# A change to a kernel

A Trainium2 kernel in Tile for eight cores. Each change is traced through the code before it is run; then its result is given, and at the end why.

## The inputs

From the reference program:

~~~python
kernel_name = 'mk_audio_tower_d1_tok_audfeat1024_r4_31e672'
~~~

The reference program's inputs, by name, type and shape, before any split over the cores:

~~~text
x: bfloat16 [32, 375, 80]
L0_tok_W1: bfloat16 [640, 256]
L0_tok_b1: bfloat16 [256]
L0_tok_W2: bfloat16 [256, 256]
L0_tok_b2: bfloat16 [256]
L0_tok_gamma: bfloat16 [256]
L0_tok_beta: bfloat16 [256]
L0_attn_kernel: bfloat16 [3, 16, 256, 64]
L0_attn_WO: bfloat16 [1, 1024, 256]
L0_ffn_shared_up: bfloat16 [1, 256, 1024]
L0_ffn_shared_down: bfloat16 [1, 1024, 256]
L0_ffn_routed_up: bfloat16 [8, 256, 1024]
L0_ffn_routed_down: bfloat16 [8, 1024, 256]
L0_ffn_router_w: bfloat16 [256, 8]
~~~

## The kernel

This version passes the check below. Parts that the changes do not touch are left out, as marked.

~~~python
from contextlib import ExitStack
import concourse.bass as bass
import concourse.tile as tile
from concourse import mybir
BF = mybir.dt.bfloat16
F32 = mybir.dt.float32
ACT = mybir.ActivationFunctionType
ALU = mybir.AluOpType
AX = mybir.AxisListType
B, S, H, D = 4, 93, 16, 64
T = B * S
NO = 11
NB = 8 + NO
POOL_COPIES = (0, 1, 2, 5, 8)
SCATTER_AT = {6: (0,), 7: (1,), 8: (2,), 9: (3,), 11: (4,), 13: (5,), 15: (6,), 17: (7,), 19: (8,)}
COPY_AT = {6: (3,), 7: (4,), 9: (6, 5), 11: (8,), 12: (7,), 13: (9,), 15: (10,)}
NS = NB * 64
F16 = mybir.dt.float16
I32 = mybir.dt.int32
TT = 124
EPS = 1e-5
GROUPS = [list(range(8))]
def input_shard_spec():
    return {"x": (("core_a", "core_b", "hbm"), None, None)}
LIMIT = 40.0
def sync_dep(tc, inst, on, kind=mybir.DependencyClass.Sync):
    tc.add_manual_dep(inst.ins, on.ins.name, mybir.DependencyInfo(kind, mybir.DependencyReason.DATA), reason="order")
def kernel(tc, ins, outs):
# ... lines 29 to 33 left out
    ):
        es = ExitStack()
        ep = es.enter_context(tc.sbuf_pool(name="e", bufs=1))
        x = ins["x"]
        xs = ep.tile([94, B, 320], BF, name="xs")
        nc.vector.memset(xs[64:94, :, 240:320], 0.0)
        nc.sync.dma_start(out=xs[0:93, :, :], in_=x[:, 0:372, :].rearrange("b (j f) d -> j b (f d)", f=4))
        CH = [(0, 107), (107, 107), (214, 106)]
        w1 = ep.tile([107, 3, 2, 256], BF, name="w1")
        W1 = ins["L0_tok_W1"].rearrange("(h r) n -> r h n", h=2)
        vec = ep.tile([4, 256], BF, name="vec")
        w2 = ep.tile([128, 2, 256], BF, name="w2")
        for c, (o, n) in enumerate(CH):
            nc.sync.dma_start(out=w1[0:n, c, :, :], in_=W1[o:o + n])
        nc.scalar.dma_start(out=xs[93:94, :, 0:240], in_=x[:, 372:375, :].rearrange("b f d -> b (f d)").unsqueeze(0))
        for i, nm in enumerate(["L0_tok_b1", "L0_tok_b2", "L0_tok_gamma", "L0_tok_beta"]):
            nc.scalar.dma_start(out=vec[i:i + 1, :], in_=ins[nm].rearrange("(a p) -> a p", a=1))
        nc.scalar.dma_start(out=w2[:], in_=ins["L0_tok_W2"].rearrange("(k p) n -> p k n", p=128))
        nc.scalar.preload_act_table_set("natural_log_exp_and_others")
        wqk = ep.tile([128, 2, 2, 1024], BF, name="wqk")
        wqkv = ep.tile([128, 3, 16, 2, 64], BF, name="wqkv")
        wo = wp.tile([128, 8, 256], BF, name="wo")
        rw = wp.tile([128, 2, 8], BF, name="rw")
        up0 = wp.tile([128, 2, 1024], BF, name="up0")
        dn0 = wp.tile([128, 8, 256], BF, name="dn0")
        wr = wp.tile([128, 8, 4096], BF, name="wr")
        for i in range(3):
            nc.sync.dma_start(out=wqkv[:, i].rearrange("p h k d -> p h (k d)"),
                              in_=ins["L0_attn_kernel"][i].rearrange("h (p k) d -> p h (k d)", k=2))
        def late_loads(after):
            wov = ins["L0_attn_WO"][0].rearrange("(d p two) m -> two d p m", two=2, p=8)
            ds = [nc.sync.dma_start(out=wo[t * 64:(t + 1) * 64, :, :], in_=wov[t]) for t in range(2)]
            ds.append(nc.sync.dma_start(out=rw[:], in_=ins["L0_ffn_router_w"].rearrange("(k p) e -> p k e", p=128)))
            for e in range(9):
                us = ins["L0_ffn_shared_up"][0] if e == 0 else ins["L0_ffn_routed_up"][e - 1]
                dd = ins["L0_ffn_shared_down"][0] if e == 0 else ins["L0_ffn_routed_down"][e - 1]
                ds.append(nc.sync.dma_start(out=up0[:] if e == 0 else wr[:, e - 1, 0:2048].rearrange("p (k f) -> p k f", k=2),
                                            in_=us.rearrange("(k p) f -> p k f", p=128)))
                ds.append(nc.sync.dma_start(out=dn0[:] if e == 0 else wr[:, e - 1, 2048:4096].rearrange("p (k m) -> p k m", k=8),
                                            in_=dd.rearrange("(k p) m -> p k m", p=128)))
            for d in ds:
                sync_dep(tc, d, after)
        identf = wp.tile([128, 128], F32, name="identf")
# ... lines 77 to 79 left out
        ident = wp.tile([128, 128], BF, name="ident")
        nc.vector.tensor_copy(ident[:], identf[:])
        ones = wp.tile([128, 128], BF, name="ones")
        nc.vector.memset(ones[:], 1.0)
        onesm = wp.tile([128, 128], BF, name="onesm")
        nc.vector.memset(onesm[:], 1.0 / 256)
        onesf = wp.tile([128, 1], F32, name="onesf")
        nc.vector.memset(onesf[:], 1.0)
        onesff = wp.tile([128, 128], F32, name="onesff")
        nc.vector.memset(onesff[:], 1.0)
        mhalf = wp.tile([128, 2], F32, name="mhalf")
        nc.vector.memset(mhalf[:], -0.5)
        epsc = wp.tile([128, 1], F32, name="epsc")
        nc.vector.memset(epsc[:], EPS)
        seli = wp.tile([32, 4], I32, name="seli")
        nc.gpsimd.iota(seli[:], [[-1, 4]], base=4, channel_multiplier=1)
        sel = wp.tile([32, 4], F32, name="sel")
        nc.vector.tensor_scalar(out=seli[:], in0=seli[:], scalar1=3, scalar2=None, op0=ALU.bitwise_and)
        nc.vector.tensor_scalar(out=sel[:], in0=seli[:], scalar1=0.0, scalar2=0.125, op0=ALU.is_equal, op1=ALU.mult)
        iotaS = wp.tile([128, NS], F16, name="iotaS")
        io8 = wp.tile([128, 8], F32, name="io8")
        io64 = wp.tile([128, 5], F32, name="io64")
        iob = wp.tile([1, NO], F32, name="iob")
        tri = wp.tile([128, 128], BF, name="tri")
        v = ep.tile([93, B, 16, 65], BF, name="v")
        def more_constants():
            nc.gpsimd.memset(v[:, :, :, 64:65], 1.0)
            nc.gpsimd.iota(iotaS[:], [[1, NS]], base=0, channel_multiplier=0, allow_small_or_imprecise_dtypes=True)
            nc.gpsimd.iota(io8[:], [[1, 8]], base=0, channel_multiplier=0, allow_small_or_imprecise_dtypes=True)
            nc.gpsimd.iota(io64[:], [[64, 5]], base=64, channel_multiplier=0, allow_small_or_imprecise_dtypes=True)
            nc.gpsimd.iota(iob[:], [[1, NO]], base=0, channel_multiplier=0, allow_small_or_imprecise_dtypes=True)
            nc.gpsimd.memset(tri[:], 1.0)
            nc.gpsimd.affine_select(out=tri[:], in_=tri[:], compare_op=ALU.is_gt, fill=0.0, base=0,
                                    pattern=[[1, 128]], channel_multiplier=-1)
        more_constants()
        wsq = ep.tile([128, 2], F32, name="wsq")
        junk = ep.tile([128, 2048], BF, name="junk")
        xT = ep.tile([107, 3, B, 94], BF, name="xT")
        hT = ep.tile([128, 2, T], F32, name="hT")
        hhi = sp.tile([128, 2, T], BF, name="hhi")
        hlo = sp.tile([128, 2, T], BF, name="hlo")
        xn = sp.tile([128, 2, T], BF, name="xn")
        with tc.psum_pool(name="p1", bufs=1) as pp:
            pwm = pp.tile([128, 128], F32, name="pwm")
            def warm(n, after=None):
                for _ in range(n):
                    mm = nc.tensor.matmul(pwm[:], ones[:], ones[:], start=True, stop=True)
                    if after is not None:
                        sync_dep(tc, mm, after)
            warm(34)
            for c, (o, n) in enumerate(CH):
                pt = pp.tile([107, B, 94], BF, name="pt", bufs=2)
# ... lines 132 to 134 left out
            pv = pp.tile([128, 4, 4], BF, name="pv", tag="sm")
# ... lines 136 to 138 left out
            vecT = sp.tile([128, 4, 4], F32, name="vecT")
            nc.vector.tensor_copy(vecT[:], pv[:])
            h1f = ep.tile([128, 2, T], F32, name="h1f")
            h1h = ep.tile([128, 2, T], BF, name="h1h")
            h1l = ep.tile([128, 2, T], BF, name="h1l")
            for m in range(2):
                ph = pp.tile([128, T], F32, name="ph", bufs=2)
# ... lines 146 to 155 left out
            h2 = ep.tile([128, 2, T], F32, name="h2")
            st6 = ep.tile([128, 2, 6], F32, name="st6")
            mv = ep.tile([128, 2, 2], F32, name="mv")
            msm = ep.tile([128, 2], F32, name="msm")
            phs = [pp.tile([128, T], F32, name="ph", bufs=2) for m in range(2)]
# ... lines 161 to 172 left out
            ps4 = pp.tile([4, 128], F32, name="ps4", tag="sm")
            nc.tensor.transpose(ps4[:], mv[:].rearrange("p a b -> p (a b)"), identf[:])
            mine = ep.tile([4, 128], F32, name="mine")
            mi = nc.vector.tensor_copy(mine[:], ps4[:])
            every = ep.tile([32, 128], F32, name="every")
# ... lines 178 to 188 left out
            pg = pp.tile([128, 2, 2], F32, name="pg", tag="sm")
            nc.tensor.matmul(pg[:].rearrange("p a b -> p (a b)"), every[:], sel[:], start=True, stop=True)
            g = ep.tile([128, 2, 2], F32, name="g")
            gi = nc.vector.tensor_copy(g[:], pg[:])
            late_loads(gi)
            warm(30, after=gi)
            var = ep.tile([128, 2], F32, name="var")
            ab = ep.tile([128, 2, 2], F32, name="ab")
# ... lines 197 to 203 left out
            hsq = ep.tile([128, 2, T], BF, name="hsq")
            for m in range(2):
                nc.vector.tensor_scalar(out=hhi[:, m, :], in0=h2[:, m, :], scalar1=ab[:, 0, m:m + 1], scalar2=ab[:, 1, m:m + 1],
                                        op0=ALU.mult, op1=ALU.add)
                nc.scalar.activation(hsq[:, m, :], h2[:, m, :], ACT.Square, scale=ab[:, 0, m:m + 1], bias=ab[:, 1, m:m + 1])
            for m in range(2):
                nc.vector.tensor_scalar(out=hT[:, m, :], in0=h2[:, m, :], scalar1=ab[:, 0, m:m + 1], scalar2=ab[:, 1, m:m + 1],
                                        op0=ALU.mult, op1=ALU.add)
                nc.gpsimd.tensor_tensor(hlo[:, m, :], hT[:, m, :], hhi[:, m, :], ALU.subtract)
            pm = pp.tile([128, T], F32, name="pm")
            pq = pp.tile([128, T], F32, name="pq")
# ... lines 215 to 219 left out
            msq = ep.tile([128, T], F32, name="msq")
            rstd = ep.tile([128, T], F32, name="rstd")
            rstdb = ep.tile([128, T], BF, name="rstdb")
            nc.scalar.activation(msq[:], pm[:], ACT.Square)
            nc.vector.tensor_tensor(rstd[:], pq[:], msq[:], ALU.subtract)
            nc.scalar.activation(rstd[:], rstd[:], ACT.Ln, bias=epsc[:])
            nc.scalar.activation(rstdb[:], rstd[:], ACT.Exp, scale=-0.5)
            cen = ep.tile([128, 2, T], BF, name="cen")
            for m in range(2):
                nc.vector.tensor_tensor(cen[:, m, :], hT[:, m, :], pm[:], ALU.subtract)
            for m in range(2):
                nc.vector.tensor_tensor(xn[:, m, :], cen[:, m, :], rstdb[:], ALU.mult)
        flag = sp.tile([1, 1], I32, name="flag")
        acc = sp.tile([128, 3, 256], F32, name="acc")
        ob = sp.tile([128, 3, 256], BF, name="ob")
        xfb = sp.tile([128, 3, 256], BF, name="xfb")
        xTh = sp.tile([128, 2, T], BF, name="xTh")
        lg = sp.tile([124, 3, 8], F32, name="lg")
        m8 = sp.tile([124, 3, 8], F32, name="m8")
        ix = sp.tile([124, 3, 8], mybir.dt.uint32, name="ix")
        def attn_tiles():
            return (ep.tile([128, 2, 8, T], BF, name="qk"), ep.tile([93, B, 1024], BF, name="an"), ep.tile([128, 8, T], BF, name="attnT"),
                    ep.tile([128, 3, 256], F32, name="xf"), ep.tile([128, 2, T], BF, name="xTl"))
        qk, an, attnT, xf, xTl = attn_tiles()
        with tc.psum_pool(name="p2", bufs=1) as pp:
            def attn_pv(b, q, pT):
                for hv in range(2):
                    po = pp.tile([93, 2, 2, 65], F32, name="po", tag="A", bufs=3)
                    for j in range(2):
                        for par in range(2):
                            jj = q * 4 + hv * 2 + j
                            nc.tensor.matmul(po[:, j, par, :], pT[:, par, hv * 2 + j, :], v[:, b, jj * 2 + par, :], start=True, stop=True)
                    rc = ep.tile([93, 4], F32, name="rc", bufs=2)
                    pf = po[:].rearrange("p a b c -> p (a b) c")
                    nc.vector.reciprocal(rc[:], pf[:, :, 64])
                    h0 = q * 8 + hv * 4
                    nc.vector.tensor_tensor(an[:, b, h0 * 64:h0 * 64 + 256].rearrange("p (h d) -> p h d", d=64), pf[:, :, 0:64],
                                            rc[:].unsqueeze(2).broadcast_to([93, 4, 64]), ALU.mult)
            def attn_tr(b):
                pt = pp.tile([128, 8, 94], BF, name="pt", tag="x", bufs=1)
                for p in range(8):
                    nc.tensor.transpose(pt[:, p, 0:93], an[:, b, p * 128:(p + 1) * 128], ident[0:93, 0:93])
                nc.scalar.copy(attnT[:, :, b * S:(b + 1) * S], pt[:, :, 0:93])
            def ln2_a(t):
                ts = slice(t * TT, (t + 1) * TT)
                ph = pp.tile([124, 256], F32, name="ph", tag="A", bufs=3)
                for p in range(8):
                    nc.tensor.matmul(ph[:], attnT[:, p, ts], wo[:, p, :], start=p == 0, stop=False)
                for src in (hhi, hlo):
                    for m in range(2):
                        nc.tensor.matmul(ph[:, m:256:2], src[:, m, ts], ident[:], start=False, stop=src is hlo and m == 1)
                s6 = ep.tile([124, 6], F32, name="s6", bufs=2)
                m2 = ep.tile([124, 2], F32, name="m2", bufs=2)
                r2 = ep.tile([124, 1], F32, name="r2", bufs=2)
                nc.vector.bn_stats(s6[:], ph[:])
                nc.vector.bn_aggr(m2[:], s6[:])
                nc.scalar.copy(acc[0:124, t, :], ph[:])
                nc.vector.tensor_scalar(out=r2[:], in0=m2[:, 1:2], scalar1=EPS, scalar2=None, op0=ALU.add)
                nc.gpsimd.tensor_tensor(r2[:], r2[:], mhalf[0:124, 0:1], ALU.pow)
                nc.vector.tensor_scalar(out=xf[0:124, t, :], in0=ph[:], scalar1=m2[:, 0:1], scalar2=r2[:],
                                        op0=ALU.subtract, op1=ALU.mult)
                nc.gpsimd.tensor_tensor(acc[0:124, t, :], acc[0:124, t, :], xf[0:124, t, :], ALU.add)
            def ln2_b(t):
                ts = slice(t * TT, (t + 1) * TT)
                px = pp.tile([128, 2, TT], F32, name="px", tag="x", bufs=1)
                for k in range(2):
                    nc.tensor.transpose(px[:, k, :], xf[0:124, t, k * 128:(k + 1) * 128], identf[0:124, 0:124])
                nc.scalar.copy(xTh[:, :, ts], px[:])
                nc.vector.tensor_tensor(xTl[:, :, ts], px[:], xTh[:, :, ts], ALU.subtract)
                nc.scalar.copy(xfb[0:124, t, :], xf[0:124, t, :])
                pl = pp.tile([124, 8], F32, name="pl", tag="A", bufs=3)
                i = 0
                for src in (xTh, xTl):
                    for k in range(2):
                        nc.tensor.matmul(pl[:], src[:, k, ts], rw[:, k, :], start=i == 0, stop=i == 3)
                        i += 1
                nc.vector.tensor_copy(lg[:, t, :], pl[:])
                nc.vector.max(m8[:, t, :], lg[:, t, :])
                nc.vector.max_index(ix[:, t, :], m8[:, t, :], lg[:, t, :])
            def project_qk():
                for j in range(8):
                    for i in range(2):
                        pq = pp.tile([128, T], F32, name="pq", tag="A", bufs=3)
                        for k in range(2):
                            nc.tensor.matmul(pq[:], wqk[:, i, k, j * 128:(j + 1) * 128], xn[:, k, :], start=k == 0, stop=k == 1)
                        (nc.vector.tensor_copy if i else nc.scalar.copy)(qk[:, i, j, :], pq[:])
            project_qk()
            def v_half(b, j):
                pq = pp.tile([93, 512], F32, name="pvv", tag="A", bufs=3)
                for k in range(2):
                    nc.tensor.matmul(pq[:], xn[:, k, b * S:(b + 1) * S], wqkv[:, 2, 8 * j:8 * j + 8, k, :], start=k == 0, stop=k == 1)
                (nc.vector.tensor_copy if j else nc.scalar.copy)(v[:, b, 8 * j:8 * j + 8, 0:64], pq[:].rearrange("p (h d) -> p h d", d=64))
            lastexp = [None]
            scl = ep.tile([128, 1], F32, name="scl")
            def scores(b, q):
                bs = slice(b * S, (b + 1) * S)
                ps = pp.tile([93, 2, 512], F32, name="ps", bufs=2)
                for j in range(4):
                    for par in range(2):
                        rs = slice(par * 64, par * 64 + 64)
                        nc.tensor.matmul(ps[:, par, j * 93:j * 93 + 93], qk[rs, 1, q * 4 + j, bs], qk[rs, 0, q * 4 + j, bs],
                                         start=True, stop=True)
                pT = ep.tile([93, 2, 4, 93], BF, name="pT", bufs=3)
                lastexp[0] = nc.scalar.activation(pT[:].rearrange("p a b c -> p a (b c)"), ps[:, :, 0:372], ACT.Exp, scale=scl[0:93, :])
                return pT
            pw = pp.tile([128, 2], F32, name="pw", tag="x", bufs=1)
            nc.tensor.matmul(pw[:], onesff[:], wsq[:], start=True, stop=True)
            nrm = ep.tile([128, 2], F32, name="nrm")
# ... lines 328 to 334 left out
            for i in range(8):
# ... lines 336 to 340 left out
                if i == 7:
                    ln2_a(0)
                if i >= 1:
# ... lines 344 to 346 left out
            attn_pv(3, 1, pTs.pop(7))
            ln2_a(1)
            attn_tr(3)
            ln2_b(0)
            ln2_a(2)
            ln2_b(1)
            ln2_b(2)
        es.close()
        ep = es.enter_context(tc.sbuf_pool(name="f", bufs=1))
        nc.gpsimd.memset(ob[96:128, :, :], 0.0)
        with tc.psum_pool(name="p4", bufs=1) as pp:
            es2 = ExitStack()
            ET = mybir.EngineType
            es2.enter_context(tc.manual_schedule(engines={ET.PE, ET.Activation, ET.DVE, ET.Pool}))
            gs = ep.tile([128, 8, T], BF, name="gs")
            def shared_up(f):
                pu = pp.tile([128, 512], F32, name="pu", tag="u", bufs=2)
                for k in range(2):
                    nc.tensor.matmul(pu[:, 0:T], up0[:, k, f * 128:(f + 1) * 128], xTh[:, k, :], start=k == 0, stop=k == 1)
                nc.scalar.activation(gs[:, f, :], pu[:, 0:T], ACT.Gelu)
            for f in range(4):
                shared_up(f)
            ixf = ep.tile([124, 3, 2], F32, name="ixf")
            nc.vector.tensor_copy(ixf[:], ix[:, :, 0:2])
            oh = ep.tile([124, 3, 2, 8], F32, name="oh")
            nc.vector.tensor_tensor(oh[:], io8[0:124, :].unsqueeze(1).unsqueeze(1).broadcast_to([124, 3, 2, 8]),
                                    ixf[:].unsqueeze(3).broadcast_to([124, 3, 2, 8]), ALU.is_equal)
            mk = ep.tile([124, 3, 8], BF, name="mk")
            nc.vector.tensor_tensor(mk[:], oh[:, :, 0, :], oh[:, :, 1, :], ALU.add)
            pc = pp.tile([128, 8], F32, name="pc", tag="d", bufs=2)
            for t in range(3):
                nc.tensor.matmul(pc[:], ones[0:124, :], mk[:, t, :], start=t == 0, stop=t == 2)
            pq = pp.tile([124, 3, 8], F32, name="pq", tag="d", bufs=2)
# ... lines 380 to 385 left out
            cmp = ep.tile([128, 8, 5], F32, name="cmp")
            nc.vector.tensor_tensor(cmp[:], pc[:].unsqueeze(2).broadcast_to([128, 8, 5]),
                                    io64[:].unsqueeze(1).broadcast_to([128, 8, 5]), ALU.is_gt)
            nb = ep.tile([128, 8], F32, name="nb")
            nc.vector.tensor_reduce(nb[:], cmp[:], AX.X, ALU.add)
            en = ep.tile([128, 8], F32, name="en")
            nc.vector.tensor_tensor_scan(en[:], onesf[:].broadcast_to([128, 8]), nb[:], 0.0, ALU.mult, ALU.add)
            st = ep.tile([128, 8], F32, name="st")
            nc.vector.tensor_tensor(st[:], en[:], nb[:], ALU.subtract)
            nc.vector.tensor_tensor(st[:], st[:], io8[:], ALU.subtract)
            nc.vector.tensor_scalar(out=st[:], in0=st[:], scalar1=64.0, scalar2=448.0, op0=ALU.mult, op1=ALU.add)
            sb = ep.tile([124, 3, 8], F32, name="sb")
            nc.vector.scalar_tensor_tensor(out=sb[:], in0=pq[:], scalar=64.0,
                                           in1=st[0:124, :].unsqueeze(1).broadcast_to([124, 3, 8]), op0=ALU.is_ge, op1=ALU.mult)
            nc.vector.tensor_tensor(sb[:], sb[:], pq[:], ALU.add)
            nc.vector.scalar_tensor_tensor(out=sb[:], in0=io8[0:124, :].unsqueeze(1).broadcast_to([124, 3, 8]), scalar=64.0,
                                           in1=sb[:], op0=ALU.mult, op1=ALU.add)
            nc.vector.tensor_tensor(oh[:], oh[:], sb[:].unsqueeze(2).broadcast_to([124, 3, 2, 8]), ALU.mult)
            sl = ep.tile([124, 3, 2], F32, name="sl")
            nc.vector.tensor_reduce(sl[:], oh[:], AX.X, ALU.add)
            pa = [pp.tile([124, 256], F32, name=f"pa{t}", tag="o", bufs=3) for t in range(3)]
# ... lines 407 to 409 left out
            G = ep.tile([124, 3, NS], BF, name="G")
            xg = ep.tile([128, 2, NS], BF, name="xg")
            HALF = [(0, 512, 512), (512, 704, 352)]
            def one_hot(o, n):
                for t in range(3):
                    ga = ep.tile([124, 704], BF, name="ga", bufs=2)
                    gb = ep.tile([124, 704], BF, name="gb", bufs=2)
                    nc.vector.tensor_scalar(out=ga[:, 0:n], in0=iotaS[0:124, o:o + n], scalar1=sl[:, t, 0:1], scalar2=None, op0=ALU.is_equal)
                    nc.vector.tensor_scalar(out=gb[:, 0:n], in0=iotaS[0:124, o:o + n], scalar1=sl[:, t, 1:2], scalar2=None, op0=ALU.is_equal)
                    nc.vector.tensor_tensor(G[:, t, o:o + n], ga[:, 0:n], gb[:, 0:n], ALU.add)
            def gather(o, n, w):
                for oc in range(o, o + n, w):
                    for m in range(2):
                        pg = pp.tile([128, 512], F32, name="pg", tag="d", bufs=2)
                        for t in range(3):
                            nc.tensor.matmul(pg[:, 0:w], xfb[0:124, t, m * 128:(m + 1) * 128], G[:, t, oc:oc + w], start=t == 0, stop=t == 2)
                        (nc.vector.tensor_copy if m else nc.scalar.copy)(xg[:, m, oc:oc + w], pg[:, 0:w])
            one_hot(*HALF[0][0:2])
            ce = ep.tile([1, NO, 8], F32, name="ce")
            nc.vector.tensor_tensor(ce[:], iob[:].unsqueeze(2).broadcast_to([1, NO, 8]),
                                    en[0:1, :].unsqueeze(1).broadcast_to([1, NO, 8]), ALU.is_ge)
            be = ep.tile([1, NO], F32, name="be")
            nc.vector.tensor_reduce(be[:], ce[:], AX.X, ALU.add)
            bi = ep.tile([1, NO], I32, name="bi")
            nc.vector.tensor_scalar(out=bi[:], in0=be[:], scalar1=7.0, scalar2=None, op0=ALU.min)
            gather(*HALF[0])
            ex = ep.tile([124, 3, 8], F32, name="ex")
            dn_ = ep.tile([124, 3, 8], F32, name="dn_")
            sm = ep.tile([124, 3], F32, name="sm")
            gt = ep.tile([124, 3, 2], F32, name="gt")
            nc.vector.tensor_tensor(ex[:], m8[:], m8[:, :, 0:1].broadcast_to([124, 3, 8]), ALU.subtract)
            nc.scalar.activation(ex[:], ex[:], ACT.Tanh, scale=0.5)
            one_hot(*HALF[1][0:2])
            nc.vector.tensor_scalar(out=dn_[:], in0=ex[:], scalar1=-1.0, scalar2=1.0, op0=ALU.mult, op1=ALU.add)
            nc.vector.reciprocal(dn_[:], dn_[:])
            nc.vector.scalar_tensor_tensor(out=ex[:], in0=ex[:], scalar=1.0, in1=dn_[:], op0=ALU.add, op1=ALU.mult)
            nc.vector.tensor_reduce(sm[:], ex[:], AX.X, ALU.add)
            nc.vector.reciprocal(sm[:], sm[:])
            nc.vector.tensor_tensor(gt[:], ex[:, :, 0:2], sm[:].unsqueeze(2).broadcast_to([124, 3, 2]), ALU.mult)
            dl = ep.tile([124, 3, 2], F32, name="dl")
            ab2 = ep.tile([124, 3, 2], F32, name="ab2")
            nc.vector.tensor_tensor(dl[:, :, 0], sl[:, :, 1], sl[:, :, 0], ALU.subtract)
            nc.vector.tensor_tensor(dl[:, :, 1], gt[:, :, 1], gt[:, :, 0], ALU.subtract)
            nc.vector.reciprocal(dl[:, :, 0], dl[:, :, 0])
            nc.vector.tensor_tensor(ab2[:, :, 0], dl[:, :, 0], dl[:, :, 1], ALU.mult)
            nc.vector.tensor_tensor(ab2[:, :, 1], ab2[:, :, 0], sl[:, :, 0], ALU.mult)
            nc.vector.tensor_tensor(ab2[:, :, 1], gt[:, :, 0], ab2[:, :, 1], ALU.subtract)
            Gg = ep.tile([124, 3, NS], BF, name="Gg")
            def gate_lines(i):
                o, n, _ = HALF[i // 3]
                t = i % 3
                li = ep.tile([124, 704], BF, name="li", bufs=2)
                nc.scalar.activation(li[:, 0:n], iotaS[0:124, o:o + n], ACT.Identity, scale=ab2[:, t, 0:1], bias=ab2[:, t, 1:2])
                nc.vector.tensor_tensor(Gg[:, t, o:o + n], li[:, 0:n], G[:, t, o:o + n], ALU.mult)
            wbs = {}
            def copy_weights(o):
                onp = o in POOL_COPIES
                et, eng = (ET.Pool, nc.gpsimd) if onp else (ET.DVE, nc.vector)
                wc = ep.tile([128, 4096], BF, name="wcp" if onp else "wcv", bufs=3)
                _, (ev,) = nc.values_load_multi_w_load_instructions(
                    bi[0:1, o:o + 1], engines=[et], min_val=0, max_val=7,
                    skip_runtime_bounds_check_because="the value was clamped to 7 and counts from 0")
                eng.tensor_copy(wc[:], wr[:, ev, :])
                wbs[o] = wc
            g1s, yTs = {}, {}
            def weights(b):
                return wr[:, b, :] if b < 8 else wbs[b - 8][:]
            def block_up(b):
                wb = weights(b)
                pu = pp.tile([128, 8, 64], F32, name="pub", tag="u", bufs=2)
                for f in range(8):
                    for k in range(2):
                        nc.tensor.matmul(pu[:, f, :], wb[:, k * 1024 + f * 128:k * 1024 + (f + 1) * 128], xg[:, k, b * 64:b * 64 + 64],
                                         start=k == 0, stop=k == 1)
                g1s[b] = ep.tile([128, 8, 64], BF, name="g1", bufs=3)
                nc.scalar.activation(g1s[b][:], pu[:], ACT.Gelu)
            def block_down(b):
                wb = weights(b)
                pd = pp.tile([128, 2, 64], F32, name="pd", tag="d", bufs=2)
                for m in range(2):
                    for f in range(8):
                        nc.tensor.matmul(pd[:, m, :], wb[:, 2048 + f * 256 + m * 128:2048 + f * 256 + (m + 1) * 128], g1s[b][:, f, :],
                                         start=f == 0, stop=f == 7)
                if b % 2 == 0:
                    yTs[b // 2] = ep.tile([128, 2, 128], BF, name="yT", bufs=3)
                nc.vector.tensor_copy(yTs[b // 2][:, :, b % 2 * 64:b % 2 * 64 + 64], pd[:])
            def scatter(i):
                n = min(128, NS - i * 128)
                pt = pp.tile([128, 5, 128], BF, name="pt", tag="x", bufs=1)
                for t in range(3):
                    nc.tensor.transpose(pt[0:n, t, 0:TT], Gg[:, t, i * 128:i * 128 + n], ident[0:124, 0:124])
                for m in range(2):
                    nc.tensor.transpose(pt[0:n, 3 + m, :], yTs[i][:, m, 0:n], ident[:])
                ST = ep.tile([128, 3, TT], BF, name="ST", bufs=3)
                nc.scalar.copy(ST[0:n], pt[0:n, 0:3, 0:TT])
                y = ep.tile([128, 2, 128], BF, name="y", bufs=3)
                nc.vector.tensor_copy(y[0:n], pt[0:n, 3:5, :])
                return ST, y
            def combine(i, STy):
                ST, y = STy
                n = min(128, NS - i * 128)
                for t in range(3):
                    nc.tensor.matmul(pa[t][:], ST[0:n, t, :], y[0:n].rearrange("p a b -> p (a b)"), start=False, stop=i == 9)
# ... lines 513 to 515 left out
            for b in range(NB + 1):
                if b < NB:
                    block_up(b)
                if b == 2:
                    gather(*HALF[1])
                if b >= 1:
                    block_down(b - 1)
                for i in list(ys):
# ... lines 524 to 526 left out
                if 3 <= b < 9:
                    gate_lines(b - 3)
# ... lines 529 to 537 left out
        with tc.If(fl > 0):
            ep = es.enter_context(tc.sbuf_pool(name="z", bufs=1))
            with tc.psum_pool(name="pz", bufs=1) as pp:
                wqk = ep.tile([128, 2, 2, 1024], BF, name="wqk")
                wqkv = ep.tile([128, 3, 16, 2, 64], BF, name="wqkv")
                v = ep.tile([93, B, 16, 65], BF, name="v")
# ... lines 544 to 552 left out
                for b in range(B):
# ... lines 554 to 556 left out
                    for q in range(2):
                        ps = pp.tile([93, 2, 512], F32, name="ps", bufs=2)
                        mx = ep.tile([93, 2, 4], F32, name="mx")
                        pe = ep.tile([93, 2, 4, 93], BF, name="pe")
# ... lines 561 to 571 left out
                        pt = pp.tile([93, 8, 94], BF, name="fpt", tag="x", bufs=1)
                        pT = ep.tile([93, 2, 4, 93], BF, name="pT", bufs=2)
# ... lines 574 to 580 left out
                for t in range(3):
                    ln2_a(t)
                    ln2_b(t)
                ixf = ep.tile([124, 3, 2], F32, name="ixf")
                nc.vector.tensor_copy(ixf[:], ix[:, :, 0:2])
                oh = ep.tile([124, 3, 2, 8], F32, name="oh")
                nc.vector.tensor_tensor(oh[:], io8[0:124, :].unsqueeze(1).unsqueeze(1).broadcast_to([124, 3, 2, 8]),
                                        ixf[:].unsqueeze(3).broadcast_to([124, 3, 2, 8]), ALU.is_equal)
                gd = ep.tile([124, 3, 8], F32, name="gd")
                ex = ep.tile([124, 3, 8], F32, name="ex")
                sm = ep.tile([124, 3], F32, name="sm")
# ... lines 592 to 598 left out
                for e in range(9):
                    wu = up0[:].rearrange("p k f -> p (k f)") if e == 0 else wr[:, e - 1, 0:2048]
                    wd = dn0[:].rearrange("p f m -> p (f m)") if e == 0 else wr[:, e - 1, 2048:4096]
                    g1 = ep.tile([128, 8, T], BF, name="g1", bufs=2)
                    for f in range(8):
                        pu = pp.tile([128, 2, 512], F32, name="ps", bufs=2)
# ... lines 605 to 608 left out
                    for t in range(3):
                        pd = pp.tile([124, 256], F32, name="pd", tag="A", bufs=3)
# ... lines 611 to 618 left out
        allo = sp.tile([128, 8, 768], BF, name="allo")
# ... lines 620 to 627 left out
~~~

## The check

Each version is built for the chip and then run in the instruction-level simulator with its race detector on. The run must end, and the outputs must be finite and agree with the reference within bounds. A version can fail by a data race, a semaphore race, a deadlock, NaN or inf, wrong values, a read of memory that it has not written, or a refusal by the build. The simulator fills memory that was never written with NaN and refuses most reads of bytes that still belong to an earlier tile. Tile gives a tile its slot at its first write; tiles of one tag take their slots in the order in which the code first writes them, while other ready work may be reordered; a deadlock over slots is found when the kernel is built.

## Change 1, to the kernel above

~~~diff
--- before.py
+++ after.py
@@ -12,7 +12,7 @@
 NO = 11
 NB = 8 + NO
 POOL_COPIES = (0, 1, 2, 5, 8)
-SCATTER_AT = {6: (0,), 7: (1,), 8: (2,), 9: (3,), 11: (4,), 13: (5,), 15: (6,), 17: (7,), 19: (8,)}
+SCATTER_AT = {9: (0,), 10: (1,), 11: (2,), 12: (3,), 13: (4,), 14: (5,), 15: (6,), 17: (7,), 19: (8,)}
 COPY_AT = {6: (3,), 7: (4,), 9: (6, 5), 11: (8,), 12: (7,), 13: (9,), 15: (10,)}
 NS = NB * 64
 F16 = mybir.dt.float16
@@ -44,11 +44,9 @@
         vec = ep.tile([4, 256], BF, name="vec")
         w2 = ep.tile([128, 2, 256], BF, name="w2")
         for c, (o, n) in enumerate(CH):
-            nc.sync.dma_start(out=w1[0:n, c, :, :], in_=W1[o:o + n])
+            (nc.sync if c == 1 else nc.scalar).dma_start(out=w1[0:n, c, :, :], in_=W1[o:o + n])
         nc.scalar.dma_start(out=xs[93:94, :, 0:240], in_=x[:, 372:375, :].rearrange("b f d -> b (f d)").unsqueeze(0))
-        for i, nm in enumerate(["L0_tok_b1", "L0_tok_b2", "L0_tok_gamma", "L0_tok_beta"]):
-            nc.scalar.dma_start(out=vec[i:i + 1, :], in_=ins[nm].rearrange("(a p) -> a p", a=1))
-        nc.scalar.dma_start(out=w2[:], in_=ins["L0_tok_W2"].rearrange("(k p) n -> p k n", p=128))
+        nc.sync.dma_start(out=w2[:], in_=ins["L0_tok_W2"].rearrange("(k p) n -> p k n", p=128))
         nc.scalar.preload_act_table_set("natural_log_exp_and_others")
         wqk = ep.tile([128, 2, 2, 1024], BF, name="wqk")
         wqkv = ep.tile([128, 3, 16, 2, 64], BF, name="wqkv")
@@ -77,6 +75,8 @@
         nc.gpsimd.memset(identf[:], 0.0)
         nc.gpsimd.affine_select(out=identf[:], in_=identf[:], compare_op=ALU.not_equal, fill=1.0, base=0,
                                 pattern=[[-1, 128]], channel_multiplier=1)
+        for i, nm in enumerate(["L0_tok_b1", "L0_tok_b2", "L0_tok_gamma", "L0_tok_beta"]):
+            nc.gpsimd.dma_start(out=vec[i:i + 1, :], in_=ins[nm].rearrange("(a p) -> a p", a=1))
         ident = wp.tile([128, 128], BF, name="ident")
         nc.vector.tensor_copy(ident[:], identf[:])
         ones = wp.tile([128, 128], BF, name="ones")
@@ -107,7 +107,7 @@
             nc.gpsimd.iota(iotaS[:], [[1, NS]], base=0, channel_multiplier=0, allow_small_or_imprecise_dtypes=True)
             nc.gpsimd.iota(io8[:], [[1, 8]], base=0, channel_multiplier=0, allow_small_or_imprecise_dtypes=True)
             nc.gpsimd.iota(io64[:], [[64, 5]], base=64, channel_multiplier=0, allow_small_or_imprecise_dtypes=True)
-            nc.gpsimd.iota(iob[:], [[1, NO]], base=0, channel_multiplier=0, allow_small_or_imprecise_dtypes=True)
+            nc.gpsimd.iota(iob[:], [[1, NO]], base=7, channel_multiplier=0, allow_small_or_imprecise_dtypes=True)
             nc.gpsimd.memset(tri[:], 1.0)
             nc.gpsimd.affine_select(out=tri[:], in_=tri[:], compare_op=ALU.is_gt, fill=0.0, base=0,
                                     pattern=[[1, 128]], channel_multiplier=-1)
@@ -126,7 +126,7 @@
                     mm = nc.tensor.matmul(pwm[:], ones[:], ones[:], start=True, stop=True)
                     if after is not None:
                         sync_dep(tc, mm, after)
-            warm(34)
+            warm(42)
             for c, (o, n) in enumerate(CH):
                 pt = pp.tile([107, B, 94], BF, name="pt", bufs=2)
                 for b in range(B):
@@ -186,12 +186,13 @@
             for i in range(2):
                 sq = nc.scalar.activation(junk[:], wqkv[:, i].rearrange("p h k d -> p (h k d)"), ACT.Square, accum_out=wsq[:, i:i + 1])
                 sync_dep(tc, sq, rl, mybir.DependencyClass.NoSync)
+            warm(14, after=mi)
             pg = pp.tile([128, 2, 2], F32, name="pg", tag="sm")
             nc.tensor.matmul(pg[:].rearrange("p a b -> p (a b)"), every[:], sel[:], start=True, stop=True)
             g = ep.tile([128, 2, 2], F32, name="g")
             gi = nc.vector.tensor_copy(g[:], pg[:])
             late_loads(gi)
-            warm(30, after=gi)
+            warm(38, after=gi)
             var = ep.tile([128, 2], F32, name="var")
             ab = ep.tile([128, 2, 2], F32, name="ab")
             nc.vector.tensor_tensor(var[:], g[:, :, 0], g[:, :, 0], ALU.mult)
@@ -205,10 +206,14 @@
             for m in range(2):
                 nc.vector.tensor_scalar(out=hhi[:, m, :], in0=h2[:, m, :], scalar1=ab[:, 0, m:m + 1], scalar2=ab[:, 1, m:m + 1],
                                         op0=ALU.mult, op1=ALU.add)
-                nc.scalar.activation(hsq[:, m, :], h2[:, m, :], ACT.Square, scale=ab[:, 0, m:m + 1], bias=ab[:, 1, m:m + 1])
+            nc.scalar.activation(hsq[:, 0, :], h2[:, 0, :], ACT.Square, scale=ab[:, 0, 0:1], bias=ab[:, 1, 0:1])
+            nc.vector.tensor_tensor(hsq[:, 1, :], hhi[:, 1, :], hhi[:, 1, :], ALU.mult)
             for m in range(2):
-                nc.vector.tensor_scalar(out=hT[:, m, :], in0=h2[:, m, :], scalar1=ab[:, 0, m:m + 1], scalar2=ab[:, 1, m:m + 1],
-                                        op0=ALU.mult, op1=ALU.add)
+                if m == 0:
+                    nc.scalar.activation(hT[:, m, :], h2[:, m, :], ACT.Identity, scale=ab[:, 0, m:m + 1], bias=ab[:, 1, m:m + 1])
+                else:
+                    nc.vector.tensor_scalar(out=hT[:, m, :], in0=h2[:, m, :], scalar1=ab[:, 0, m:m + 1], scalar2=ab[:, 1, m:m + 1],
+                                            op0=ALU.mult, op1=ALU.add)
                 nc.gpsimd.tensor_tensor(hlo[:, m, :], hT[:, m, :], hhi[:, m, :], ALU.subtract)
             pm = pp.tile([128, T], F32, name="pm")
             pq = pp.tile([128, T], F32, name="pq")
@@ -220,15 +225,17 @@
             msq = ep.tile([128, T], F32, name="msq")
             rstd = ep.tile([128, T], F32, name="rstd")
             rstdb = ep.tile([128, T], BF, name="rstdb")
-            nc.scalar.activation(msq[:], pm[:], ACT.Square)
-            nc.vector.tensor_tensor(rstd[:], pq[:], msq[:], ALU.subtract)
-            nc.scalar.activation(rstd[:], rstd[:], ACT.Ln, bias=epsc[:])
-            nc.scalar.activation(rstdb[:], rstd[:], ACT.Exp, scale=-0.5)
             cen = ep.tile([128, 2, T], BF, name="cen")
+            HV = [slice(0, 186), slice(186, 372)]
+            for hs in HV:
+                nc.scalar.activation(msq[:, hs], pm[:, hs], ACT.Square)
+                nc.vector.tensor_tensor(rstd[:, hs], pq[:, hs], msq[:, hs], ALU.subtract)
+                nc.scalar.activation(rstd[:, hs], rstd[:, hs], ACT.Ln, bias=epsc[:])
+                nc.scalar.activation(rstdb[:, hs], rstd[:, hs], ACT.Exp, scale=-0.5)
             for m in range(2):
                 nc.vector.tensor_tensor(cen[:, m, :], hT[:, m, :], pm[:], ALU.subtract)
-            for m in range(2):
-                nc.vector.tensor_tensor(xn[:, m, :], cen[:, m, :], rstdb[:], ALU.mult)
+            for hs in HV:
+                nc.vector.tensor_tensor(xn[:, :, hs], cen[:, :, hs], rstdb[:, hs].unsqueeze(1).broadcast_to([128, 2, 186]), ALU.mult)
         flag = sp.tile([1, 1], I32, name="flag")
         acc = sp.tile([128, 3, 256], F32, name="acc")
         ob = sp.tile([128, 3, 256], BF, name="ob")
@@ -260,26 +267,29 @@
                 for p in range(8):
                     nc.tensor.transpose(pt[:, p, 0:93], an[:, b, p * 128:(p + 1) * 128], ident[0:93, 0:93])
                 nc.scalar.copy(attnT[:, :, b * S:(b + 1) * S], pt[:, :, 0:93])
-            def ln2_a(t):
+            m2s, r2s, phs2 = {}, {}, {}
+            def ln2_mm(t):
                 ts = slice(t * TT, (t + 1) * TT)
-                ph = pp.tile([124, 256], F32, name="ph", tag="A", bufs=3)
-                for p in range(8):
-                    nc.tensor.matmul(ph[:], attnT[:, p, ts], wo[:, p, :], start=p == 0, stop=False)
+                ph = phs2[t] = pp.tile([124, 256], F32, name="ph", tag="A", bufs=3)
                 for src in (hhi, hlo):
                     for m in range(2):
-                        nc.tensor.matmul(ph[:, m:256:2], src[:, m, ts], ident[:], start=False, stop=src is hlo and m == 1)
+                        nc.tensor.matmul(ph[:, m:256:2], src[:, m, ts], ident[:], start=src is hhi and m == 0, stop=False)
+                for p in range(8):
+                    nc.tensor.matmul(ph[:], attnT[:, p, ts], wo[:, p, :], start=False, stop=p == 7)
+            def ln2_stats(t):
                 s6 = ep.tile([124, 6], F32, name="s6", bufs=2)
-                m2 = ep.tile([124, 2], F32, name="m2", bufs=2)
-                r2 = ep.tile([124, 1], F32, name="r2", bufs=2)
-                nc.vector.bn_stats(s6[:], ph[:])
+                m2 = m2s[t] = ep.tile([124, 2], F32, name="m2", bufs=3)
+                r2 = r2s[t] = ep.tile([124, 1], F32, name="r2", bufs=3)
+                nc.vector.bn_stats(s6[:], phs2[t][:])
                 nc.vector.bn_aggr(m2[:], s6[:])
-                nc.scalar.copy(acc[0:124, t, :], ph[:])
                 nc.vector.tensor_scalar(out=r2[:], in0=m2[:, 1:2], scalar1=EPS, scalar2=None, op0=ALU.add)
                 nc.gpsimd.tensor_tensor(r2[:], r2[:], mhalf[0:124, 0:1], ALU.pow)
-                nc.vector.tensor_scalar(out=xf[0:124, t, :], in0=ph[:], scalar1=m2[:, 0:1], scalar2=r2[:],
+            def ln2_xf(t):
+                nc.vector.tensor_scalar(out=xf[0:124, t, :], in0=phs2[t][:], scalar1=m2s[t][:, 0:1], scalar2=r2s[t][:],
                                         op0=ALU.subtract, op1=ALU.mult)
+                nc.scalar.copy(acc[0:124, t, :], phs2[t][:])
                 nc.gpsimd.tensor_tensor(acc[0:124, t, :], acc[0:124, t, :], xf[0:124, t, :], ALU.add)
-            def ln2_b(t):
+            def ln2_tr(t):
                 ts = slice(t * TT, (t + 1) * TT)
                 px = pp.tile([128, 2, TT], F32, name="px", tag="x", bufs=1)
                 for k in range(2):
@@ -287,6 +297,8 @@
                 nc.scalar.copy(xTh[:, :, ts], px[:])
                 nc.vector.tensor_tensor(xTl[:, :, ts], px[:], xTh[:, :, ts], ALU.subtract)
                 nc.scalar.copy(xfb[0:124, t, :], xf[0:124, t, :])
+            def ln2_lg(t):
+                ts = slice(t * TT, (t + 1) * TT)
                 pl = pp.tile([124, 8], F32, name="pl", tag="A", bufs=3)
                 i = 0
                 for src in (xTh, xTl):
@@ -338,19 +350,36 @@
                 v_half(b, q)
                 if i in (3, 5, 7):
                     attn_tr(b - 1)
-                if i == 7:
-                    ln2_a(0)
-                if i >= 1:
+                if 1 <= i < 7:
                     attn_pv((i - 1) // 2, (i - 1) % 2, pTs.pop(i - 1))
             pre = nc.scalar.preload_act_table_set("gelu_and_others")
             sync_dep(tc, pre, lastexp[0], mybir.DependencyClass.NoSync)
-            attn_pv(3, 1, pTs.pop(7))
-            ln2_a(1)
-            attn_tr(3)
-            ln2_b(0)
-            ln2_a(2)
-            ln2_b(1)
-            ln2_b(2)
+            with tc.manual_schedule(engines={mybir.EngineType.PE, mybir.EngineType.Activation, mybir.EngineType.DVE, mybir.EngineType.Pool}):
+                def fill(n):
+                    pf = pp.tile([93, 2, 512], F32, name="ps", bufs=2)
+                    for _ in range(n):
+                        nc.tensor.matmul(pf[:, 0, 0:128], ones[:, 0:93], ones[:], start=True, stop=True)
+                attn_pv(3, 0, pTs.pop(6))
+                attn_pv(3, 1, pTs.pop(7))
+                ln2_mm(0)
+                ln2_stats(0)
+                attn_tr(3)
+                ln2_mm(1)
+                ln2_stats(1)
+                ln2_xf(0)
+                ln2_mm(2)
+                ln2_tr(0)
+                ln2_stats(2)
+                ln2_xf(1)
+                fill(6)
+                ln2_lg(0)
+                ln2_tr(1)
+                ln2_xf(2)
+                fill(6)
+                ln2_lg(1)
+                ln2_tr(2)
+                fill(10)
+                ln2_lg(2)
         es.close()
         ep = es.enter_context(tc.sbuf_pool(name="f", bufs=1))
         nc.gpsimd.memset(ob[96:128, :, :], 0.0)
@@ -388,18 +417,17 @@
                                     io64[:].unsqueeze(1).broadcast_to([128, 8, 5]), ALU.is_gt)
             nb = ep.tile([128, 8], F32, name="nb")
             nc.vector.tensor_reduce(nb[:], cmp[:], AX.X, ALU.add)
+            ni = ep.tile([128, 8], F32, name="ni")
             en = ep.tile([128, 8], F32, name="en")
-            nc.vector.tensor_tensor_scan(en[:], onesf[:].broadcast_to([128, 8]), nb[:], 0.0, ALU.mult, ALU.add)
+            nc.vector.tensor_tensor_scan(en[:], onesf[:].broadcast_to([128, 8]), nb[:], 7.0, ALU.mult, ALU.add)
+            nc.vector.tensor_tensor(ni[:], nb[:], io8[:], ALU.add)
             st = ep.tile([128, 8], F32, name="st")
-            nc.vector.tensor_tensor(st[:], en[:], nb[:], ALU.subtract)
-            nc.vector.tensor_tensor(st[:], st[:], io8[:], ALU.subtract)
-            nc.vector.tensor_scalar(out=st[:], in0=st[:], scalar1=64.0, scalar2=448.0, op0=ALU.mult, op1=ALU.add)
+            nc.vector.tensor_tensor(st[:], en[:], ni[:], ALU.subtract)
             sb = ep.tile([124, 3, 8], F32, name="sb")
             nc.vector.scalar_tensor_tensor(out=sb[:], in0=pq[:], scalar=64.0,
                                            in1=st[0:124, :].unsqueeze(1).broadcast_to([124, 3, 8]), op0=ALU.is_ge, op1=ALU.mult)
-            nc.vector.tensor_tensor(sb[:], sb[:], pq[:], ALU.add)
-            nc.vector.scalar_tensor_tensor(out=sb[:], in0=io8[0:124, :].unsqueeze(1).broadcast_to([124, 3, 8]), scalar=64.0,
-                                           in1=sb[:], op0=ALU.mult, op1=ALU.add)
+            nc.vector.tensor_tensor(sb[:], sb[:], io8[0:124, :].unsqueeze(1).broadcast_to([124, 3, 8]), ALU.add)
+            nc.vector.scalar_tensor_tensor(out=sb[:], in0=sb[:], scalar=64.0, in1=pq[:], op0=ALU.mult, op1=ALU.add)
             nc.vector.tensor_tensor(oh[:], oh[:], sb[:].unsqueeze(2).broadcast_to([124, 3, 2, 8]), ALU.mult)
             sl = ep.tile([124, 3, 2], F32, name="sl")
             nc.vector.tensor_reduce(sl[:], oh[:], AX.X, ALU.add)
@@ -409,14 +437,14 @@
                     nc.tensor.matmul(pa[t][:], gs[:, f, t * TT:(t + 1) * TT], dn0[:, f, :], start=f == 0, stop=False)
             G = ep.tile([124, 3, NS], BF, name="G")
             xg = ep.tile([128, 2, NS], BF, name="xg")
-            HALF = [(0, 512, 512), (512, 704, 352)]
-            def one_hot(o, n):
-                for t in range(3):
-                    ga = ep.tile([124, 704], BF, name="ga", bufs=2)
-                    gb = ep.tile([124, 704], BF, name="gb", bufs=2)
-                    nc.vector.tensor_scalar(out=ga[:, 0:n], in0=iotaS[0:124, o:o + n], scalar1=sl[:, t, 0:1], scalar2=None, op0=ALU.is_equal)
-                    nc.vector.tensor_scalar(out=gb[:, 0:n], in0=iotaS[0:124, o:o + n], scalar1=sl[:, t, 1:2], scalar2=None, op0=ALU.is_equal)
-                    nc.vector.tensor_tensor(G[:, t, o:o + n], ga[:, 0:n], gb[:, 0:n], ALU.add)
+            PARTS = [(0, 256, 256), (256, 256, 256), (512, 704, 352)]
+            def one_hot(part, t):
+                o, n, _ = PARTS[part]
+                ga = ep.tile([124, 704], BF, name="ga", bufs=2)
+                gb = ep.tile([124, 704], BF, name="gb", bufs=2)
+                nc.vector.tensor_scalar(out=ga[:, 0:n], in0=iotaS[0:124, o:o + n], scalar1=sl[:, t, 0:1], scalar2=None, op0=ALU.is_equal)
+                nc.vector.tensor_scalar(out=gb[:, 0:n], in0=iotaS[0:124, o:o + n], scalar1=sl[:, t, 1:2], scalar2=None, op0=ALU.is_equal)
+                nc.vector.tensor_tensor(G[:, t, o:o + n], ga[:, 0:n], gb[:, 0:n], ALU.add)
             def gather(o, n, w):
                 for oc in range(o, o + n, w):
                     for m in range(2):
@@ -424,7 +452,10 @@
                         for t in range(3):
                             nc.tensor.matmul(pg[:, 0:w], xfb[0:124, t, m * 128:(m + 1) * 128], G[:, t, oc:oc + w], start=t == 0, stop=t == 2)
                         (nc.vector.tensor_copy if m else nc.scalar.copy)(xg[:, m, oc:oc + w], pg[:, 0:w])
-            one_hot(*HALF[0][0:2])
+            for part in range(2):
+                for t in range(3):
+                    one_hot(part, t)
+                gather(*PARTS[part])
             ce = ep.tile([1, NO, 8], F32, name="ce")
             nc.vector.tensor_tensor(ce[:], iob[:].unsqueeze(2).broadcast_to([1, NO, 8]),
                                     en[0:1, :].unsqueeze(1).broadcast_to([1, NO, 8]), ALU.is_ge)
@@ -432,31 +463,30 @@
             nc.vector.tensor_reduce(be[:], ce[:], AX.X, ALU.add)
             bi = ep.tile([1, NO], I32, name="bi")
             nc.vector.tensor_scalar(out=bi[:], in0=be[:], scalar1=7.0, scalar2=None, op0=ALU.min)
-            gather(*HALF[0])
             ex = ep.tile([124, 3, 8], F32, name="ex")
             dn_ = ep.tile([124, 3, 8], F32, name="dn_")
             sm = ep.tile([124, 3], F32, name="sm")
             gt = ep.tile([124, 3, 2], F32, name="gt")
             nc.vector.tensor_tensor(ex[:], m8[:], m8[:, :, 0:1].broadcast_to([124, 3, 8]), ALU.subtract)
             nc.scalar.activation(ex[:], ex[:], ACT.Tanh, scale=0.5)
-            one_hot(*HALF[1][0:2])
-            nc.vector.tensor_scalar(out=dn_[:], in0=ex[:], scalar1=-1.0, scalar2=1.0, op0=ALU.mult, op1=ALU.add)
-            nc.vector.reciprocal(dn_[:], dn_[:])
-            nc.vector.scalar_tensor_tensor(out=ex[:], in0=ex[:], scalar=1.0, in1=dn_[:], op0=ALU.add, op1=ALU.mult)
-            nc.vector.tensor_reduce(sm[:], ex[:], AX.X, ALU.add)
-            nc.vector.reciprocal(sm[:], sm[:])
-            nc.vector.tensor_tensor(gt[:], ex[:, :, 0:2], sm[:].unsqueeze(2).broadcast_to([124, 3, 2]), ALU.mult)
-            dl = ep.tile([124, 3, 2], F32, name="dl")
             ab2 = ep.tile([124, 3, 2], F32, name="ab2")
-            nc.vector.tensor_tensor(dl[:, :, 0], sl[:, :, 1], sl[:, :, 0], ALU.subtract)
-            nc.vector.tensor_tensor(dl[:, :, 1], gt[:, :, 1], gt[:, :, 0], ALU.subtract)
-            nc.vector.reciprocal(dl[:, :, 0], dl[:, :, 0])
-            nc.vector.tensor_tensor(ab2[:, :, 0], dl[:, :, 0], dl[:, :, 1], ALU.mult)
-            nc.vector.tensor_tensor(ab2[:, :, 1], ab2[:, :, 0], sl[:, :, 0], ALU.mult)
-            nc.vector.tensor_tensor(ab2[:, :, 1], gt[:, :, 0], ab2[:, :, 1], ALU.subtract)
+            def gate_lines_setup():
+                nc.vector.tensor_scalar(out=dn_[:], in0=ex[:], scalar1=-1.0, scalar2=1.0, op0=ALU.mult, op1=ALU.add)
+                nc.vector.reciprocal(dn_[:], dn_[:])
+                nc.vector.scalar_tensor_tensor(out=ex[:], in0=ex[:], scalar=1.0, in1=dn_[:], op0=ALU.add, op1=ALU.mult)
+                nc.vector.tensor_reduce(sm[:], ex[:], AX.X, ALU.add)
+                nc.vector.reciprocal(sm[:], sm[:])
+                nc.vector.tensor_tensor(gt[:], ex[:, :, 0:2], sm[:].unsqueeze(2).broadcast_to([124, 3, 2]), ALU.mult)
+                dl = ep.tile([124, 3, 2], F32, name="dl")
+                nc.vector.tensor_tensor(dl[:, :, 0], sl[:, :, 1], sl[:, :, 0], ALU.subtract)
+                nc.vector.tensor_tensor(dl[:, :, 1], gt[:, :, 1], gt[:, :, 0], ALU.subtract)
+                nc.vector.reciprocal(dl[:, :, 0], dl[:, :, 0])
+                nc.vector.tensor_tensor(ab2[:, :, 0], dl[:, :, 0], dl[:, :, 1], ALU.mult)
+                nc.vector.tensor_tensor(ab2[:, :, 1], ab2[:, :, 0], sl[:, :, 0], ALU.mult)
+                nc.vector.tensor_tensor(ab2[:, :, 1], gt[:, :, 0], ab2[:, :, 1], ALU.subtract)
             Gg = ep.tile([124, 3, NS], BF, name="Gg")
             def gate_lines(i):
-                o, n, _ = HALF[i // 3]
+                o, n = ((0, 512), (512, 704))[i // 3]
                 t = i % 3
                 li = ep.tile([124, 704], BF, name="li", bufs=2)
                 nc.scalar.activation(li[:, 0:n], iotaS[0:124, o:o + n], ACT.Identity, scale=ab2[:, t, 0:1], bias=ab2[:, t, 1:2])
@@ -491,7 +521,7 @@
                         nc.tensor.matmul(pd[:, m, :], wb[:, 2048 + f * 256 + m * 128:2048 + f * 256 + (m + 1) * 128], g1s[b][:, f, :],
                                          start=f == 0, stop=f == 7)
                 if b % 2 == 0:
-                    yTs[b // 2] = ep.tile([128, 2, 128], BF, name="yT", bufs=3)
+                    yTs[b // 2] = ep.tile([128, 2, 128], BF, name="yT", bufs=6)
                 nc.vector.tensor_copy(yTs[b // 2][:, :, b % 2 * 64:b % 2 * 64 + 64], pd[:])
             def scatter(i):
                 n = min(128, NS - i * 128)
@@ -516,16 +546,20 @@
             for b in range(NB + 1):
                 if b < NB:
                     block_up(b)
-                if b == 2:
-                    gather(*HALF[1])
+                if b == 5:
+                    gather(*PARTS[2])
                 if b >= 1:
                     block_down(b - 1)
+                if b < 3:
+                    one_hot(2, b)
+                if b == 3:
+                    gate_lines_setup()
                 for i in list(ys):
                     combine(i, ys.pop(i))
                 for i in SCATTER_AT.get(b, ()):
                     ys[i] = scatter(i)
-                if 3 <= b < 9:
-                    gate_lines(b - 3)
+                if 5 <= b < 11:
+                    gate_lines(b - 5)
                 for o in COPY_AT.get(b, ()):
                     copy_weights(o)
             ys[9] = scatter(9)
@@ -579,8 +613,11 @@
                         attn_pv(b, q, pT)
                     attn_tr(b)
                 for t in range(3):
-                    ln2_a(t)
-                    ln2_b(t)
+                    ln2_mm(t)
+                    ln2_stats(t)
+                    ln2_xf(t)
+                    ln2_tr(t)
+                    ln2_lg(t)
                 ixf = ep.tile([124, 3, 2], F32, name="ixf")
                 nc.vector.tensor_copy(ixf[:], ix[:, :, 0:2])
                 oh = ep.tile([124, 3, 2, 8], F32, name="oh")
~~~

### Trace

1. The diff, hunk by hunk:
- `SCATTER_AT`: scatters 0 to 5 move to trips 9 to 14.
- `w1`, `w2`, `vec` loads: other issuing queues; `vec` goes to gpsimd after `identf`.
- `iob`: base 7.
- `warm`: 42, a new 14 after `mi`, 38.
- `hsq`, `hT`: one half of each changes engine.
- `msq`/`rstd`/`rstdb`/`xn`: column halves of 186.
- `ln2_a`/`ln2_b` become `ln2_mm`, `ln2_stats`, `ln2_xf`, `ln2_tr`, `ln2_lg`; the identity matmuls go first; `m2`, `r2` get 3 slots.
- Tail of p2: a manual schedule with `fill` tiles on tag `ps`.
- `en`, `ni`, `st`, `sb`: rearranged arithmetic.
- `HALF` becomes `PARTS`; one-hots, gathers, gate setup and gate lines move; `yT` gets 6 slots.
- The fallback calls the five new functions.

2. Loads. `w1` chunks 0 and 2 go to the scalar queue, chunk 1 to sync; the destinations `w1[0:n, c]` are unchanged. The four `vec` rows still land at `vec[i:i + 1, :]`, with no transpose, so gpsimd may issue them. Their reader is the group that fills `pv`, which comes later in code; Tile tracks the tile `vec` whichever queue loads it. The deciding readers are partly left out, but no name changes.

3. `warm(14, after=mi)`. Could PE wait on itself? `mi` copies `ps4`, written by a PE transpose earlier in the code, and the added matmuls depend on `mi`, so the chain is transpose, `mi`, warm. `pg` then takes the `sm` slot once `mi` has read `ps4`. `pwm` is its own bank, written with `start=True, stop=True`, and its values have no printed reader. No cycle.

4. LN1. `hsq[:, 1, :]` is now `hhi` squared, and `hhi[:, 1, :]` is written in the loop just above. Rounding `hhi` to bf16 adds relative error of about 2^-8 per squared element, averaged over 256 features, into a result that was bf16 already. `hT[:, 0, :]` comes from Identity with per-partition scale and bias; the Trainium skill's ScalarE page puts cheap functions such as identity in every table set. Both halves of `hT` are written before `hlo` and `cen` read them.

5. Halves 0:186 and 186:372 cover T = 372. `msq`, `rstd`, `rstdb` are each written on `hs` before being read on the same `hs`. `xn[:, :, hs]` has shape [128, 2, 186], matching the broadcast of `rstdb`. Complete.

6. Accumulation in `ln2_mm`. Is it safe that the `start` matmul writes only even columns? `ph[:, 0:256:2]` with `start=True` clears the written bits of the whole bank over 124 partitions, hence all four quadrants, and sets the even columns. hhi, m=1 meets clear bits on odd columns and overwrites. Both `hlo` matmuls then find set bits and add, and the eight `wo` matmuls add over all 256. The PSUM page states that first_mm clears the bank's bits and a clear bit means overwrite, so the old sum is reproduced.

7. Attention tail. Trips 1 to 6 consume pT 0 to 5; `pTs.pop(6)` and `pTs.pop(7)` follow, so two of three `pT` slots wait. `attn_pv(3, 0)` and `(3, 1)` fill `an[:, 3]` before `attn_tr(3)`. `ln2_mm(0)` reads attnT columns 0:124 (batches 0, 1); `ln2_mm(1)` reads 124:248 (1, 2), with batch 2 transposed at i = 7 by `attn_tr(b - 1)`; `ln2_mm(2)` reads 248:372 after `attn_tr(3)`.

8. Tag A slots under fixed order. The four `po` tiles are freed by DVE reads that precede the stats. ph0, ph1, ph2 then hold three slots. Does `ln2_lg(0)` starve? Its `pl` is the next tile and needs ph0, whose last readers are in `ln2_xf(0)`, placed before it on DVE and ACT. Before pl1, ph1 is freed by `ln2_xf(1)`; before pl2, ph2 is freed by `ln2_xf(2)`. All come earlier. Tag `x`: pt(3), px0, px1, px2, each with its readers issued before the next writer. `ln2_tr(t)` follows `ln2_xf(t)` for every t.

9. `fill` tiles use tag `ps`, after all eight score tiles; each is released by its own last matmul. Shapes: `ones[:, 0:93]` gives 93 rows, 128 columns, one bank. Banks: A 3 + ps 2×2 + x 1 = 8. `m2`, `r2` have one slot per t; the delayed `xf` reads its own statistics through `m2s[t]` and `r2s[t]`. Pool's pow runs between `stats` and `xf`; `acc` is copied by ACT before the Pool add.

10. Routing arithmetic. Scan with initial 7: en = 7 + C, C the running sum. `ce` compares 7+i with 7+C: unchanged. st = 7 + C − nb − io8, the old st divided by 64. New sb = ((pq≥64)·st + io8)·64 + pq equals the old expression. `ni` is written before `st`. The last instruction takes one PSUM input, `pq`.

11. Gathers. Parts cover 0:256, 256:512 and 512:1216. Each `gather` follows its three `one_hot` calls. Tag `d`: the first `pg` tiles take slots of `pc` and `pq`, whose reads (`cmp`, `sb`) are earlier on DVE. Part 2 one-hots run in trips 0, 1, 2, its gather at trip 5, and `block_up(8)` first reads column 512 at trip 8. Block 7 ends at 512, already gathered.

12. Gates. `gate_lines_setup` at trip 3 writes `ab2`; lines 0 to 2 at trips 5 to 7 fill Gg 0:512, lines 3 to 5 at trips 8 to 10 fill the rest. Scatter 0 at trip 9 and 3 at trip 12 read below 512; scatter 4 at 13 reads 512 on.

13. Scatters and `yT`. Scatter i needs blocks 2i and 2i+1, done by trip 2i+2: 2, 10, 12 and 14 for i = 0, 4, 5, 6, against 9, 13, 14 and 15. `yT` 6 is first written at trip 13 (block 12) and needs yT 0's slot, read at trip 9. yT 7 at trip 15 needs yT 1, read at 10; yT 9 at trip 19 needs yT 3, read at 12. With only three slots this order would stall; six close it. At most one `ys` entry passes from trip to trip.

14. Space: three more `yT` slots are 1,536 bytes in pool f, which opens after the larger pool e closes; e itself grows by only one small `m2` and `r2` slot. The fallback calls the five functions in order with the same tags.

15. No fault was found. The riskiest access is the half-width start of `ph`, closed by the bank-wide bit clear in step 6; next is the yT rotation, closed by `bufs=6`. The forecast is a pass, with the unseen lines and the nested manual schedule as the remaining risk.

Verdict before the run: it passes the check (chance of passing: 86 in 100).

### Result

The version passed the check.

## Why change 1 passed

A near version deadlocked:

~~~text
concourse.bass_interp.DeadlockException: Deadlock detected!
Tile wcp_1608 (needed by I-1612, InstTensorCopy from kernel.py::502) is waiting for a slot of tag 'wcp' (without tag= or offset=, a tile's tag is its name) of pool 'f' (bufs=3); all of that tag's slots are held by wcp_1148, wcp_1153, wcp_1158.
Tile yT_1502 (needed by I-1503, InstTensorCopy from kernel.py::525) is waiting for a slot of tag 'yT' (without tag= or offset=, a tile's tag is its name) of pool 'f' (bufs=3); all of that tag's slots are held by yT_1223, yT_1308, yT_1416.
[cut]
~~~

From that version to this one:

~~~diff
--- before.py
+++ after.py
@@ -44,6 +44,6 @@
         vec = ep.tile([4, 256], BF, name="vec")
         w2 = ep.tile([128, 2, 256], BF, name="w2")
-        nc.scalar.dma_start(out=w1[0:107, 0:2, :, :], in_=W1[0:214].rearrange("(c r) h n -> r c h n", c=2))
-        nc.sync.dma_start(out=w1[0:106, 2, :, :], in_=W1[214:320])
+        for c, (o, n) in enumerate(CH):
+            (nc.sync if c == 1 else nc.scalar).dma_start(out=w1[0:n, c, :, :], in_=W1[o:o + n])
         nc.scalar.dma_start(out=xs[93:94, :, 0:240], in_=x[:, 372:375, :].rearrange("b f d -> b (f d)").unsqueeze(0))
         nc.sync.dma_start(out=w2[:], in_=ins["L0_tok_W2"].rearrange("(k p) n -> p k n", p=128))
@@ -522,5 +522,5 @@
                                          start=f == 0, stop=f == 7)
                 if b % 2 == 0:
-                    yTs[b // 2] = ep.tile([128, 2, 128], BF, name="yT", bufs=3)
+                    yTs[b // 2] = ep.tile([128, 2, 128], BF, name="yT", bufs=6)
                 nc.vector.tensor_copy(yTs[b // 2][:, :, b % 2 * 64:b % 2 * 64 + 64], pd[:])
             def scatter(i):
~~~

The place most easily broken is the `yT` rotation. `yT` k is first written on DVE by `block_down(2k)` in trip 2k+1, and its slot is free only after `scatter(k)`. The new `SCATTER_AT` moves scatter 0 to trip 9.

With three slots, `yT` 3 in trip 7 needs the slot of `yT` 0. The near version's message shows this: `yT_1502` waits while `yT_1223`, `yT_1308`, `yT_1416` hold all three, likely `yT` 0, 1 and 2. DVE, in fixed order, would stop at block 6's copy out of `pd`. Tag `d` has two slots, so the `pd` of block 8 in trip 9 finds none, and PE does not reach `scatter(0)` later in that trip. The `wcp_1608` line is likely a consequence: the fourth Pool copy needs a slot whose copied weights block 8 must still read. The cut part of the message is not known.

`bufs=6` removes the cycle: `yT` 6 to 9 are first written in trips 13, 15, 17 and 19, and need the slots that scatters 0 to 3 free in trips 9 to 12. The deciding rule, that a tile's first write waits for a slot of its tag to be released, comes from the message and Tile's slot rule. No program came out of the near version, so nothing reached a chip.

The trace in hindsight. Step 13 decided it: it set the first writes of `yT` against the scatters that free the slots, and said three slots would stall. The near version's message confirms that. Recounted: 3 × 512 = 1,536 bytes in step 14, 8 banks in step 9, columns 512 + 704 = 1,216 in step 11, and trips 13, 15 and 19 against 9, 10 and 12. Step 2 rested partly on left-out readers of `vec`, and step 15 named the unseen lines and the nested schedule as the remaining doubt. The pass settles both for the simulator; a run on the chip is not run. Step 15 ranked the half-width `start` above `yT`, though the near version broke at `yT`.

To carry over. When a change delays the reader of a rotating tile under a fixed engine order, set the trip of each tile's first write against the trip that frees the slot it reuses, counting order inside a trip, and check that `bufs` covers the gap.
